# A change to a kernel

A Trainium2 kernel in raw Bass. Each change is traced through the code before it is run; then its result is given, and at the end why.

## The inputs

From the reference program:

~~~python
kernel_name = 'mk_xattn_ffn_d4_seqx_r8_13dc83'
~~~

The reference program's inputs, by name, type and shape:

~~~text
x: float32 [16, 64, 128]
ctx_1024: float32 [16, 64, 128]
mask_BxSxS2_ik0: int32 [16, 64, 64]
L0_ffn_ln_scale: float32 [128]
L0_ffn_ln_bias: float32 [128]
L0_ffn_attn_w: float32 [128, 128]
L0_ffn_attn_b: float32 [128]
L0_ffn_gate_w: float32 [8, 128]
L0_ffn_w1: float32 [8, 128, 512]
L0_ffn_b1: float32 [8, 512]
L0_ffn_w2: float32 [8, 512, 128]
L0_ffn_b2: float32 [8, 128]
L0_ffn_next_w: float32 [128, 128]
L0_ffn_next_b: float32 [128]
L1_xattn_Wq: float32 [128, 128]
L1_xattn_bq: float32 [128]
L1_xattn_Wk: float32 [128, 128]
L1_xattn_bk: float32 [128]
L1_xattn_Wv: float32 [128, 128]
L1_xattn_bv: float32 [128]
L1_xattn_Wo: float32 [128, 128]
L1_xattn_bo: float32 [128]
L1_ffn_w_gate: float32 [16, 128]
L1_ffn_w1_e: float32 [16, 64, 128]
L1_ffn_w3_e: float32 [16, 64, 128]
L1_ffn_w2_e: float32 [16, 128, 64]
L1_ffn_w1_s: float32 [128, 128]
L1_ffn_w3_s: float32 [128, 128]
L1_ffn_w2_s: float32 [128, 128]
L2_ffn_Wq: float32 [16, 128, 64]
L2_ffn_Wk: float32 [16, 128, 64]
L2_ffn_Wv: float32 [16, 8, 128, 64]
L2_ffn_Wo: float32 [16, 8, 64, 128]
L2_ffn_Wsel_v: float32 [16, 8, 128]
L2_ffn_Wsel_o: float32 [16, 8, 128]
L2_ffn_ln1_g: float32 [128]
L2_ffn_ln1_b: float32 [128]
L2_ffn_ln2_g: float32 [128]
L2_ffn_ln2_b: float32 [128]
L2_ffn_W1: float32 [128, 512]
L2_ffn_b1: float32 [512]
L2_ffn_W2: float32 [512, 128]
L2_ffn_b2: float32 [128]
L3_xattn_W_kv: float32 [128, 256]
L3_xattn_b_kv: float32 [256]
L3_xattn_W_q: float32 [128, 128]
L3_xattn_b_q: float32 [128]
L3_xattn_W_o: float32 [128, 128]
L3_xattn_b_o: float32 [128]
L3_ffn_Wg: float32 [128, 16]
L3_ffn_bg: float32 [16]
L3_ffn_w1: float32 [16, 128, 128]
L3_ffn_b1: float32 [16, 1]
L3_ffn_w2: float32 [16, 128, 128]
L3_ffn_b2: float32 [16, 1]
L3_ffn_w3: float32 [16, 128, 128]
L3_ffn_b3: float32 [16, 1]
~~~

## The kernel

This version passes the check below. Parts that the changes do not touch are left out, as marked.

~~~python
from contextlib import ExitStack
import concourse.bass as bass
from concourse import mybir
F32 = mybir.dt.float32
BF16 = mybir.dt.bfloat16
F32R = mybir.dt.float32r
I32 = mybir.dt.int32
ALU = mybir.AluOpType
ACT = mybir.ActivationFunctionType
AX = mybir.AxisListType
P = 128
T = 8
S = 64
TOK = 1024
# ... lines 15 to 18 left out
MASKED = -1.0e30
HIDDEN = -1.0e20 * 8.0 ** 0.5
COLS = dict(ln_scale=1, ln_bias=1, attn_b=1, b1_0=32, b2_0=8, bq1=1, bq1p=1, bk1=1, bk1p=1,
# ... lines 22 to 28 stand in the diff
def offsets(sizes):
    at, out = 0, {}
    for name, n in sizes.items():
        out[name] = (at, n)
        at += n
    return out, at
COL_AT, NCOL = offsets(COLS)
ROW_AT, NROW = offsets(ROWS)
CONST_AT, NCONST = offsets(CONSTS)
WB_AT, NWB = offsets(WB)
L0W = 2 * 4096 + 2 * 128
L1W = 3 * 9 * 128
L2W = 512 + 1024 + 1024
L3W = 3 * 16 * 128
L1_AT = 2 * L2W
L1_LAG = 2
TOP2_AT = [[0], [1], [2], [3], [4, 5], [], [], [6]]
L3_LAG = 3
STAGE = max(L0W, L1_AT + L1W, L3W)
ATT = {0: 0, 1: 1, 3: 2}
LN_ROWS = [0, 1, 0, 1, 0, 1, 0, 1, 1, 0, 1]
# ... lines 50 to 55 left out
def psum_plan():
# ... lines 57 to 59 left out
    def attention(i):
        for t in range(T + 1):
            if t < T:
                job(f"s{i}.{t}", 2, 1)
            if t >= 1:
                job(f"p{i}.{t - 1}")
# ... lines 66 to 108 left out
    for hp in range(HP):
# ... lines 110 to 148 left out
def build(nc, io):
    with ExitStack() as ctx:
        def sb(name, shape, dt=F32):
            return ctx.enter_context(nc.sbuf_tensor(name, shape, dt))
        def sb_twice(name, shape, count=1):
            with ExitStack() as scope:
                plain = [scope.enter_context(nc.sbuf_tensor(f"{name}{i}", shape, F32)) for i in range(count)]
            rounded = [sb(f"{name}{i}_r", shape, F32R) for i in range(count)]
            return plain, rounded
# ... lines 158 to 165 stand in the diff
        VX = [sb(f"VX{i}", [P, 2 * T, HP, 2, 9]) for i in range(2)]
        KT = sb("KT", [P, TOK])
# ... lines 168 to 175 stand in the diff
        rows = sb("rows_sb", [P, NROW])
        consts = sb("consts_sb", [P, NCONST])
        sel = sb("sel_sb", [96, NSEL, P], BF16)
        bmask = sb("bmask_sb", [P, 64 + 128 + 128], BF16)
        stats = sb("stats", [P, T, 6])
        meanvar = sb("meanvar", [P, T, 2])
        vareps = sb("vareps", [P, T])
        rstd = sb("rstd", [P, T])
        minus_half = sb("minus_half", [P, T])
        mx2 = sb("mx", [P, 2, 16])
        rsum2 = sb("rsum", [P, 2, 16])
        SC = sb("SC", [P, T, 16])
        small = sb("small", [P, 1024])
        G3 = sb("G3", [P, T, 96], BF16)
# ... lines 190 to 196 stand in the diff
        def col(name, i=0, n=1):
            at = COL_AT[name][0]
            return cols[:, at + i:at + i + n]
        def row(name):
            at, n = ROW_AT[name]
            return rows[:, at:at + n]
        def const(name):
            at, n = CONST_AT[name]
            return consts[:, at:at + n]
        def weight(name):
            at, n = WB_AT[name]
            return wb[:, at:at + n]
        def half(x, p):
            return x[:, 512 * p:512 * p + 512]
        def over(x, n, at=1):
            shape = list(x.shape)
            shape.insert(at, n)
            return x.unsqueeze(at).broadcast_to(shape)
        ident = const("ident")
# ... lines 216 to 218 left out
        w1_0 = stage[:, 0:4096].rearrange("p (t n) -> p t n", t=T)
        w2_0 = stage[:, 4096:8192].rearrange("p (t c n) -> p t c n", t=T, c=4)
        attn_w = stage[:, 8192:8320]
# ... lines 222 to 227 stand in the diff
        GVO = big[:, 0:2, :].rearrange("p a (t v g) -> p (a t) v g", t=4, v=2)
        YG = [big[:, 2, :], big[:, 3, :]]
        AT = [big[:, 4, :], big[:, 5, :]]
        ROTQ = XT[0][:, :]
        ROTK = ON[:, :, :].rearrange("p t n -> p (t n)")
        w_qkv_hi = [k[:, :, :, :].rearrange("p b h k -> p (b h k)")[:, 0:1536] for k in KX_r]
        w_qkv_lo = [stage_r[:, 1536 * i:1536 * (i + 1)] for i in range(2)]
        X2_hi = PT_r[1][:, :]
# ... lines 236 to 243 stand in the diff
        ld_x = sem("ld_x")
        ld_small = sem("ld_small")
        ld_ctxT = sem("ld_ctxT")
# ... lines 247 to 253 left out
        ld_l1 = sem("ld_l1")
        ld_qkv = [sem(f"ld_qkv{i}") for i in range(2)]
        ld_o = [sem(f"ld_o{i}") for i in range(2)]
        ld_l3 = sem("ld_l3")
# ... lines 258 to 272 left out
        at_exp = sem("at_exp")
        at_out = sem("at_out")
        x_added = sem("x_added")
# ... lines 276 to 281 stand in the diff
        qkv_lo = sem("qkv_lo")
        roped = sem("roped")
        v_ready = sem("v_ready")
# ... lines 285 to 299 left out
        def slot(name):
            return psum[:, slot_of[name], :]
        def take(pe, name):
            if read_before[name]:
                pe.wait_ge(slot_read[slot_of[name]], read_before[name])
            return slot(name)
        def full(name):
            return slot_full[slot_of[name]]
        def read(name):
            return slot_read[slot_of[name]]
        def wait_full(eng, name, banks=2):
            eng.wait_ge(slot_full[slot_of[name]], full_before[name] + banks)
        def wait_read(eng, name, reads=1):
            eng.wait_ge(slot_read[slot_of[name]], read_before[name] + reads)
        block = ctx.enter_context(nc.Block())
        @block.sync
        def _(sp):
# ... lines 317 to 325 left out
            sp.dma_start(stage[:, L1_AT:L1_AT + L1W], io["w_l1"]).then_inc(ld_l1, 16)
# ... lines 327 to 334 left out
            sp.dma_start(stage[:, 0:L3W], io["w_l3"]).then_inc(ld_l3, 16)
# ... lines 336 to 341 left out
        def _(pool):
            steps = [0]
            def settle(ins):
                steps[0] += 1
                ins.then_inc(pool_step, 1)
                pool.wait_ge(pool_step, steps[0])
            def rsqrt(l):
                for p in range(2):
                    q = slice(4 * p, 4 * p + 4)
                    pool.wait_ge(ln_var, 2 * l + p + 1)
                    pool.tensor_tensor(rstd[:, q], vareps[:, q], minus_half[:, q], ALU.pow).then_inc(ln_rstd, 1)
            def add_row(l, name):
                pool.wait_ge(xn_ready, 2 * l + 2)
                pool.tensor_tensor(X[:, :, :], X[:, :, :], over(row(name), T), ALU.add).then_inc(x_added, 1)
            def keys(i, t):
# ... lines 357 to 359 left out
                src = (ctxT if i == 0 else KT)[:, 128 * t:128 * t + 128].rearrange("p (b k) -> p b k", b=2)
                pool.tensor_tensor(KX[t % 2][:, :, :, :], over(src, H, 2),
                                   over(over(const("headof"), S, 2), 2, 1), ALU.mult).then_inc(kx_ready, 1)
# ... lines 363 to 374 left out
            pool.memset(G3[:, :, :], 0.0).then_inc(cleared, 1)
# ... lines 376 to 383 left out
            for p in range(2):
                q = slice(4 * p, 4 * p + 4)
                pool.wait_ge(nx_gelu, p + 1)
                pool.tensor_tensor(X[:, q, :], X[:, q, :], ON[:, q, :], ALU.add).then_inc(x_added, 1)
# ... lines 388 to 393 left out
            attention_keys(1)
            def split_qkv(hp):
                pool.wait_ge(qkv_hi, hp + 1)
# ... lines 397 to 405 stand in the diff
                wait_read(pool, f"{'qk'[m]}a.{hp}")
                wait_read(pool, f"{'qk'[m]}b.{hp}")
                dst, rot = (QT[:, :], ROTQ) if m == 0 else (KT[:, :], ROTK)
                pool.tensor_tensor(dst, dst, rot, ALU.add).then_inc(roped, 1)
            def mix_values(hp, t):
# ... lines 411 to 416 left out
                pool.tensor_tensor(V2[:, t, :, :], yb[:, :, 0, :], yb[:, :, 1, :], ALU.add).then_inc(v_ready, 1)
            def divide(hp):
                pool.wait_ge(s_recip, hp + 1)
                pb = PB[:, hp % 2, :].rearrange("p (g k) -> p g k", g=16)
                pool.tensor_tensor(pb, pb, over(rsum2[:, hp % 2, :], 64, 2), ALU.mult).then_inc(s_norm, 1)
# ... lines 422 to 436 left out
            pool.tensor_tensor(XN[0][:, :, :], XN[0][:, :, :], over(row("b2_2"), T), ALU.add).then_inc(y1_ready, 1)
# ... lines 438 to 446 left out
        def _(act):
# ... lines 448 to 457 left out
            def columns(n, scale=None, bias=None):
                for p in range(2):
                    wait_full(act, f"x.{n}", p + 1)
                    out, src = half(XT[n % 2], p), half(slot(f"x.{n}"), p)
                    if scale is None:
# ... lines 463 to 470 stand in the diff
                            .then_inc(at_exp, 1)
                    if t >= 1:
                        u = t - 1
                        if u >= 2:
                            act.wait_ge(acc_full, ACC_COUNT[f"att{i}"] + u - 1)
                        for p in range(2):
                            wait_full(act, f"p{i}.{u}", p + 1)
                            act.activation(half(PT[u % 2], p), half(slot(f"p{i}.{u}"), p), ACT.Copy)\
                                .then_inc(read(f"p{i}.{u}"), 1)
            def out_columns(i):
                for p in range(2):
                    wait_full(act, f"ot{i}", p + 1)
                    act.activation(half(OC, p), half(slot(f"ot{i}"), p), ACT.Copy).then_inc(read(f"ot{i}"), 1)
            def gate_columns(name, out):
                wait_full(act, name, 1)
                act.activation(out, slot(name)[0:96, 0:512].bitcast(BF16), ACT.Copy).then_inc(read(name), 1)
# ... lines 487 to 490 left out
            for p in range(2):
                wait_full(act, "xa", p + 1)
                act.activation(half(XAT, p), half(slot("xa"), p), ACT.Identity, bias=col("attn_b"))\
                    .then_inc(read("xa"), 1)
            act.wait_ge(vx_ready, 1)
            for t in range(T):
# ... lines 497 to 499 left out
                for c in range(4):
                    f = slice(128 * c, 128 * c + 128)
                    ins = act.activation(big[:, 2 + t % 2, f], slot(f"h.{t}")[:, f], ACT.Gelu,
                                         bias=col("b1_0", 4 * t + c))
                ins.then_inc(read(f"h.{t}"), 1)
            for p in range(2):
                q = slice(4 * p, 4 * p + 4)
# ... lines 507 to 518 stand in the diff
            for c in range(9):
                if c >= 2:
                    wait_read(act, f"U.{c - 2}")
                for p in range(2):
                    wait_full(act, f"G.{c}", p + 1)
                    act.activation(half(SG[c % 2], p), half(slot(f"G.{c}"), p), ACT.Silu)\
# ... lines 525 to 535 stand in the diff
            columns(5)
            wait_read(act, "x.5", 2)
            act.activation(X2_hi, XT[1][:, :], ACT.Copy).then_inc(x2_hi, 1)
            for g in range(2):
                wait_full(act, f"gs.{g}")
                act.activation(big[:, g, :], slot(f"gs.{g}"), ACT.Sigmoid).then_inc(read(f"gs.{g}"), 1)
            def numerators(hp):
                wait_read(act, f"s.{hp}")
                act.activation(PB[:, hp % 2, :], PB[:, hp % 2, :], ACT.Exp, scale=64.0 ** -0.5).then_inc(s_exp, 1)
            numerators(0)
            for hp in range(HP):
                for p in range(2):
                    wait_full(act, f"pt.{hp}", p + 1)
                    act.activation(half(PT[0], p), half(slot(f"pt.{hp}"), p), ACT.Copy).then_inc(read(f"pt.{hp}"), 1)
# ... lines 550 to 553 left out
                for b in range(2):
                    wait_full(act, f"o.{hp}", b + 1)
                    act.activation(OC[:, :].rearrange("p (t b q) -> p t b q", t=T, b=2)[:, :, b, :],
                                   half(slot(f"o.{hp}"), b).rearrange("p (t q) -> p t q", t=T), ACT.Copy)\
                        .then_inc(read(f"o.{hp}"), 1)
# ... lines 559 to 562 left out
            for p in range(2):
                wait_full(act, "k3", p + 1)
                act.activation(half(KT, p), half(slot("k3"), p), ACT.Identity, bias=col("bk3"))\
                    .then_inc(read("k3"), 1)
            columns(6, col("ln1_g"), col("ln1_b"))
            for c in range(4):
                wait_full(act, f"f.{c}")
                act.activation(big[:, c, :], slot(f"f.{c}"), ACT.Relu, bias=col("b1_2", c)).then_inc(read(f"f.{c}"), 1)
            columns(7)
            for p in range(2):
# ... lines 573 to 584 stand in the diff
                               bias=row(f"b{m}_3")[:, e:e + 1]).then_inc(read(name), 1)
            act.wait_ge(l3_shift, 1)
            act.activation(small[:, 0:128], small[:, 0:128], ACT.Exp).then_inc(l3_exp, 1)
# ... lines 588 to 595 left out
        def _(dve):
            steps = [0]
            def settle(ins):
                steps[0] += 1
                ins.then_inc(dve_step, 1)
                dve.wait_ge(dve_step, steps[0])
            def norm(l, src, wait=None):
                dst = XN[LN_ROWS[l]]
                for p in range(2):
# ... lines 605 to 613 left out
                    dve.tensor_scalar(vareps[:, q], meanvar[:, q, 1], EPS, None, ALU.add).then_inc(ln_var, 1)
                for p in range(2):
                    dve.wait_ge(ln_rstd, 2 * l + p + 1)
                    for t in range(4 * p, 4 * p + 4):
                        ins = dve.tensor_scalar(dst[:, t, :], src[:, t, :], meanvar[:, t, 0:1], rstd[:, t:t + 1],
# ... lines 619 to 626 stand in the diff
                        if t >= 3:
                            wait_full(dve, f"p{i}.{t - 3}")
                        sc = slot(name).rearrange("p (h k) -> p h k", h=H)
                        m = mx2[:, t % 2, :]
                        settle(dve.tensor_reduce(m, sc, AX.X, ALU.max))
                        dve.tensor_tensor(PB[:, t % 3, :].rearrange("p (h k) -> p h k", h=H), sc,
                                          over(m, S, 2), ALU.subtract).then_inc(read(name), 1)
                    if t >= 2:
                        u = t - 2
                        dve.wait_ge(acc_full, ACC_COUNT[f"att{i}"] + u + 1)
                        o = ACC[:, 512 * (u % 2):512 * (u % 2) + 144].rearrange("p (h d) -> p h d", h=H)
                        r = rsum2[:, u % 2, :]
                        settle(dve.reciprocal(r, o[:, :, 8]))
                        dve.tensor_tensor(ON[:, u, :].rearrange("p (h d) -> p h d", h=H), o[:, :, 0:8],
                                          over(r, 8, 2), ALU.mult).then_inc(at_out, 1)
                        if i == 0:
                            dve.wait_ge(at_out, u + 1)
                            ins = dve.tensor_tensor(X[:, u, :], X[:, u, :], ON[:, u, :], ALU.add)
                if i == 0:
                    settle(ins)
            def values(i, bias, v):
                for n in range(2):
                    name = f"v{i}.{n}"
                    for m in range(2):
                        wait_full(dve, name, m + 1)
                        for j in range(2):
                            rows_j = slice(64 * j, 64 * j + 64)
                            dve.tensor_tensor(
# ... lines 655 to 657 left out
                                ALU.add).then_inc(read(name), 1)
            def rope1(a, b, bias_a, bias_b, out, done):
                for p in range(2):
                    wait_full(dve, a, p + 1)
                    v = lambda x: half(x, p).rearrange("p (b k) -> p b k", k=S)
                    dve.scalar_tensor_tensor(out=v(out), in0=v(slot(a)), scalar=bias_a, in1=over(const("cos1"), 8),
                                             op0=ALU.add, op1=ALU.mult).then_inc(read(a), 1)
                    wait_full(dve, b, p + 1)
                    dve.scalar_tensor_tensor(out=v(PB[:, 0, :]), in0=v(slot(b)), scalar=bias_b,
                                             in1=over(const("sin1"), 8), op0=ALU.add, op1=ALU.mult)\
                        .then_inc(read(b), 1)
                    wait_read(dve, b, p + 1)
                    dve.tensor_tensor(half(out, p), half(out, p), half(PB[:, 0, :], p), ALU.add).then_inc(done, 1)
            def add_out(name):
                for p in range(2):
                    q = slice(4 * p, 4 * p + 4)
                    wait_full(dve, name, p + 1)
                    dve.tensor_tensor(X[:, q, :], X[:, q, :], half(slot(name), p).rearrange("p (t n) -> p t n", t=4),
                                      ALU.add).then_inc(read(name), 1)
                wait_read(dve, name, 2)
            def three_parts(gates, dst, n, rest):
                settle(dve.tensor_copy(dst(0), gates))
                settle(dve.tensor_tensor(rest, gates, dst(0), ALU.subtract))
                settle(dve.tensor_copy(dst(1), rest))
                settle(dve.tensor_tensor(rest, rest, dst(1), ALU.subtract))
                dve.tensor_copy(dst(2), rest).then_inc(gates_ready, 1)
            def ranks(v, n, lt, work, work2, out):
                a, b = over(v, n, 2), over(v, n, 3)
                settle(dve.tensor_tensor(work, a, b, ALU.is_equal))
                settle(dve.tensor_tensor(work, work, over(lt, T), ALU.mult))
                settle(dve.tensor_tensor(work2, a, b, ALU.is_gt))
                settle(dve.tensor_tensor(work, work, work2, ALU.add))
                settle(dve.tensor_reduce(out, work, AX.X, ALU.add))
# ... lines 691 to 706 left out
            dve.tensor_scalar(maskB[:, :, :], maskI, 0.0, HIDDEN, ALU.is_equal, ALU.mult).then_inc(mask_ready, 1)
            for p in range(2):
                dve.wait_ge(acc_full, ACC_COUNT["eo"] + 4 * p + 4)
                dve.tensor_tensor(half(OC, p).rearrange("p (t n) -> p t n", t=4),
                                  half(ACC, p).rearrange("p (t n) -> p t n", t=4),
                                  over(col("b2_0", 4 * p, 4), P, 2), ALU.add).then_inc(acc_read, 1)
            for p in range(2):
                q = slice(4 * p, 4 * p + 4)
                wait_full(dve, "nx", p + 1)
                dve.tensor_tensor(ON[:, q, :], half(slot("nx"), p).rearrange("p (t n) -> p t n", t=4),
# ... lines 717 to 748 stand in the diff
            settle(dve.tensor_tensor(pairs[:, :, 5:6], s4[:, :, 0:1], s4[:, :, 3:4], ALU.add))
            settle(dve.tensor_reduce(small[:, 192:224], pairs, AX.X, ALU.max))
            ranks(gsum, 4, const("lt4").rearrange("p (a b) -> p a b", a=4), w4[0], w4[1], grank)
            settle(dve.tensor_scalar(grank, grank, 2.0, 2.0, ALU.is_lt, ALU.mult))
            settle(dve.tensor_scalar(grank, grank, -2.0, None, ALU.add))
# ... lines 754 to 767 stand in the diff
                if L1_LAG <= c < 8 + L1_LAG:
                    gated(c - L1_LAG)
            dve.wait_ge(acc_full, ACC_COUNT["l1"] + 9)
            settle(dve.tensor_tensor(X[:, :, :], X[:, :, :], ACC.rearrange("p (t n) -> p t n", t=T), ALU.add))
            norm(5, X)
            wait_full(dve, "s2")
            s2 = slot("s2").rearrange("p (t k) -> p t k", t=T)
            p2 = PB[:, 0, :].rearrange("p (t k) -> p t k", t=T)
            settle(dve.tensor_reduce(mx[:, 0:8], s2, AX.X, ALU.max))
            dve.tensor_tensor(p2, s2, over(mx[:, 0:8], P, 2), ALU.subtract).then_inc(read("s2"), 1)
# ... lines 778 to 780 left out
            for t in range(T):
# ... lines 782 to 784 left out
                if t % 4 == 3:
                    ins.then_inc(read("o2"), 1)
            wait_read(dve, "o2", 2)
            norm(6, X)
            def rope2_product(hp, k):
# ... lines 790 to 794 left out
                dst = ((QT[:, :], ROTQ), (KT[:, :], ROTK))[m][n]
                v = lambda x: x.rearrange("p (b k) -> p b k", k=S)
                dve.tensor_tensor(v(dst), v(slot(name)), over(const(("cos2", "sin2")[n]), 16), ALU.mult)\
                    .then_inc(read(name), 1)
# ... lines 799 to 802 left out
            def top2(hp, part):
                s2 = GVO[:, :, :, 16 * hp:16 * hp + 16].rearrange("p t v (j e) -> p (t v) j e", j=2)
                src, out = (s2, first) if part < 3 else (left, eq)
                prefer = over(over(const("prefer"), 2), 2 * T)
# ... lines 807 to 819 left out
                if part == 6:
                    if hp >= 2:
                        wait_full(dve, f"gt2.{hp // 2 - 1}", 1)
                    at = 48 * (hp % 2)
                    three_parts(GVO[:, :, 1, 16 * hp:16 * hp + 16],
                                lambda i: G3[:, :, at + 16 * i:at + 16 * i + 16], 16, rest2)
            def shifted(hp):
# ... lines 827 to 832 left out
                dve.tensor_tensor(PB[:, hp % 2, :].rearrange("p (g k) -> p g k", g=16), sc,
                                  over(mx2[:, hp % 2, :], S, 2), ALU.subtract).then_inc(read(name), 1)
# ... lines 835 to 841 left out
            def gate_values(hp, t):
# ... lines 843 to 846 left out
                dve.tensor_tensor(YG[t % 2].rearrange("p (g v) -> p g v", v=64),
                                  slot(name).rearrange("p (g v) -> p g v", v=64),
                                  over(GVO[:, t, 0, 16 * hp:16 * hp + 16], 64, 2), ALU.mult)\
                    .then_inc(read(name), 1)
            def gate_outputs(hp, e):
# ... lines 852 to 858 left out
                dve.tensor_tensor(AT[e % 2], OC[:, :], slot(name), ALU.mult).then_inc(read(name), 1)
            dve.wait_ge(x2_hi, 1)
            dve.tensor_tensor(X2_lo, XT[1][:, :], X2_hi.bitcast(F32), ALU.subtract).then_inc(x2_lo, 1)
# ... lines 862 to 895 left out
            for p in range(2):
                q = slice(4 * p, 4 * p + 4)
                dve.wait_ge(acc_full, ACC_COUNT["ff"] + p + 1)
                ins = dve.tensor_tensor(XN[0][:, q, :], XN[0][:, q, :],
                                        half(ACC, p).rearrange("p (t n) -> p t n", t=4), ALU.add)
            settle(ins)
            norm(8, XN[0])
            settle(dve.tensor_tensor(XN[1][:, :, :], XN[1][:, :, :], over(row("ln2_g"), T), ALU.mult))
# ... lines 904 to 910 stand in the diff
            logits = small[:, 0:128]
            by_batch = logits.rearrange("p (b k) -> p b k", b=2)
            work = small[:, 128:256]
            rowgate = small[:, 256:384].rearrange("p (t e) -> p t e", t=T)
# ... lines 915 to 921 stand in the diff
            dve.tensor_tensor(by_batch, by_batch, over(mx[:, 0:2], S, 2), ALU.subtract).then_inc(l3_shift, 1)
            dve.wait_ge(l3_exp, 1)
            settle(dve.tensor_reduce(rsum[:, 0:2], by_batch, AX.X, ALU.add))
# ... lines 925 to 930 stand in the diff
                settle(ins)
                for b in range(2):
# ... lines 933 to 940 stand in the diff
            three_parts(rowgate, lambda i: G3[:, :, 16 * i:16 * i + 16], 16, rest)
            dve.wait_ge(gates_ready, 10)
# ... lines 943 to 948 stand in the diff
                    dve.wait_ge(acc_full, ACC_COUNT["l3"] + e - 1)
                dve.tensor_tensor(A3[e % 2], A2[e % 4], slot(f"E3.{e}"), ALU.mult)\
                    .then_inc(read(f"E3.{e}"), 1)
            dve.wait_ge(acc_full, ACC_COUNT["l3"] + 16)
            for t in range(T):
                ins = dve.scalar_tensor_tensor(out=X[:, t, :], in0=ACC[:, 128 * t:128 * t + 128],
                                               scalar=outbias[:, t:t + 1], in1=X[:, t, :], op0=ALU.add, op1=ALU.add)
            ins.then_inc(x_final, 1)
        @block.tensor
        def _(pe):
            def done(ins, name):
                ins.then_inc(full(name), 1)
            def rows_to_columns(n, src=None):
# ... lines 962 to 964 left out
                for t in range(T):
                    if t % 4 == 0:
                        pe.wait_ge(xn_ready, 2 * l + t // 4 + 1)
                    ins = pe.transpose(s[:, 128 * t:128 * t + 128], XN[LN_ROWS[l]][:, t, :], ident)
                    if t % 4 == 3:
                        done(ins, name)
            def project(name, w, x, wait=None):
                s = take(pe, name)
                for p in range(2):
# ... lines 974 to 979 stand in the diff
                s = take(pe, name)
                for t in range(T):
# ... lines 982 to 998 left out
            def attention(i, q, wait_q, mask, v):
                for t in range(T + 2):
                    if t < T:
                        name = f"s{i}.{t}"
                        wait_q(t // 4)
                        pe.wait_ge(kx_ready, 8 * ATT[i] + t + 1)
                        s = take(pe, name)
                        for n in range(2):
                            out = half(s, n)
                            if mask is not None:
                                pe.matmul(out, identb, over(mask(t), 8), start=True, stop=True)
                            for bb in range(2):
                                tok = 128 * t + 64 * bb
                                ins = pe.matmul(out[64 * bb:64 * bb + 64, :], q[:, tok:tok + 64],
                                                KX[t % 2][:, bb, 8 * n:8 * n + 8, :],
                                                start=mask is None, stop=True, skip_group_check=True)
                            done(ins, name)
                    if 1 <= t <= T:
                        u = t - 1
                        name = f"p{i}.{u}"
                        pe.wait_ge(at_exp, 8 * ATT[i] + u + 1 + (i == 3))
                        s = take(pe, name)
                        for hp in range(HP):
                            c = slice(128 * hp, 128 * hp + 128)
                            ins = pe.transpose(s[:, c], PB[:, u % 3, c], ident)
                            if hp % 4 == 3:
                                done(ins, name)
                    if t >= 2:
                        u = t - 2
                        if u == 0:
                            v[1]()
                        wait_read(pe, f"p{i}.{u}", 2)
                        if u >= 2:
                            pe.wait_ge(at_out, 8 * ATT[i] + u - 1)
                        for hp in range(HP):
                            for bb in range(2):
                                at = 512 * (u % 2) + 18 * hp
                                ins = pe.matmul(ACC[64 * bb:64 * bb + 64, at:at + 18],
                                                PT[u % 2][:, 128 * hp + 64 * bb:128 * hp + 64 * bb + 64],
                                                VX[v[0]][:, 2 * u + bb, hp, :, :], start=True, stop=True)
                        ins.then_inc(acc_full, 1)
            def attention_out(i, w):
# ... lines 1041 to 1047 left out
                project_rows(f"out{i}", OC, w, lambda p: wait_read(pe, name, p + 1))
# ... lines 1049 to 1057 left out
            def accumulate(x, w, first, last):
                for t in range(T):
                    ins = pe.matmul(ACC[:, 128 * t:128 * t + 128], x[:, 128 * t:128 * t + 128], w,
                                    start=first and t % 4 == 0, stop=True, skip_group_check=True)
                ins.then_inc(acc_full, 1)
            pe.wait_ge(ld_small, 48)
            rows_to_columns(0)
            attention(0, XT[0], lambda p: wait_read(pe, "x.0", p + 1), lambda t: causal,
# ... lines 1066 to 1098 left out
            project_rows("nx", OC, next_w, lambda p: pe.wait_ge(acc_read, p + 1))
            rows_to_columns(2)
            project("qa", weight("wq1"), XT[0], columns_there(2))
            project("qb", weight("wq1p"), XT[0])
            attention(1, QT, lambda p: pe.wait_ge(q_ready, p + 1), None, (1, lambda: wait_read(pe, "v1.1", 4)))
            attention_out(1, weight("wo1"))
            rows_to_columns(3)
            s = take(pe, "rt")
            wait_read(pe, "x.3", 2)
            for t in range(T):
# ... lines 1109 to 1120 stand in the diff
                    wait_read(pe, "gt1")
                if L1_LAG <= c < 8 + L1_LAG:
                    expand(f"E1.{c - L1_LAG}", SEL_DUO + c - L1_LAG, GT)
# ... lines 1124 to 1130 stand in the diff
                wait_read(pe, "x.4", p + 1)
                pe.matmul(half(s, p), identb, over(blocks, 4), start=True, stop=True, skip_group_check=True)
                for t in range(4 * p, 4 * p + 4):
                    c = slice(128 * t, 128 * t + 128)
                    ins = pe.matmul(s[:, c], XT[0][:, c], ctxT[:, c], start=False, stop=True,
                                    skip_group_check=True)
                done(ins, "s2")
# ... lines 1138 to 1154 left out
            for g in range(2):
                s = take(pe, f"gs.{g}")
                wait_read(pe, "x.5", 2)
                for t in range(4):
                    ins = pe.matmul(s[:, 256 * t:256 * t + 256],
                                    XT[1][:, 128 * (4 * g + t):128 * (4 * g + t) + 128], weight("wsel"),
# ... lines 1161 to 1178 stand in the diff
                pe.wait_ge(roped, 2 * hp + 2)
                for t in range(T):
                    for b in range(2):
# ... lines 1182 to 1273 left out
            attention(3, QT, lambda p: wait_read(pe, "q3", p + 1), lambda t: maskB[:, t, :],
# ... lines 1275 to 1277 left out
            s = take(pe, "lg")
            wait_read(pe, "x.8", 2)
            for t in range(T):
# ... lines 1281 to 1294 stand in the diff
                    done(pe.transpose(s[:, 0:128], small[:, 0:128], ident), "vt")
                    pe.wait_ge(gates_ready, 10)
                    gate_columns("gt3", lambda t: G3[:, t, :])
                    wait_read(pe, "gt3")
                if L3_LAG <= e < 16 + L3_LAG:
                    expand(f"E3.{e - L3_LAG}", SEL_ONE + e - L3_LAG, GT)
                u = e - L3_LAG - 1
# ... lines 1302 to 1304 left out
def kernel(**inputs):
# ... lines 1306 to 1321 left out
        return np.concatenate([parts[n] for n in sizes], 1)
# ... lines 1323 to 1371 left out
    sign1 = np.where(d % 8 < 4, -1, 1)[:, None]
    inv2 = (f32(10000.0) ** (-np.arange(16, dtype=f32) / f32(16)))[d % 16]
    ang2 = (inv2[:, None] * s[None]).astype(f32)
    turned = (d % 64 < 32)[:, None]
    sign2 = np.where(d % 32 < 16, -1, 1)[:, None]
    lower = lambda n: np.tile(np.tri(n, n, -1).reshape(1, n * n), (P, 1))
# ... lines 1378 to 1384 stand in the diff
    bmask[:, 64:192] = np.where(d[None] // 64 == d[:, None] // 64, 0, MASKED)
    bmask[:, 192:320] = np.eye(P)
    arrays["bmask"] = bmask.astype(ml_dtypes.bfloat16)
    sel = np.zeros((96, NSEL, P), f32)
    for part in range(3):
        for half in range(2):
            to = slice(64 * half, 64 * half + 64)
# ... lines 1392 to 1408 left out
~~~

## The check

Each version is built for the chip and then run in the instruction-level simulator with its race detector on. The run must end, and the outputs must be finite and agree with the reference within bounds. A version can fail by a data race, a semaphore race, a deadlock, NaN or inf, wrong values, a read of memory that it has not written, or a refusal by the build. The simulator fills memory that was never written with NaN and refuses most reads of bytes that still belong to an earlier tile. The race detector takes semaphore waits and drains, with what follows from them, as order. Queue order serves between TensorE's matmuls and transposes, except in the row-tile case below; on another engine it does not order a compute instruction's write after an earlier compute instruction's read, whatever the distance. It also counts as data races, when nothing orders them, two engines on one PSUM bank and 32-partition quadrant, reads included; two matmuls from different row tiles of one tiling mode into one bank and quadrant; and two Pool instructions in which different Q7 cores both read or both write the same 16 partitions, the cores being counted from each operand's start partition. A wait on an engine's compute instruction covers its earlier compute instructions. Most reads of SBUF or PSUM bytes last written under another tensor's name are refused, padding included.

## Change 1, to the kernel above

~~~diff
--- before.py
+++ after.py
@@ -22,7 +22,7 @@
             bk3=1, bq3=1, ln1_g=1, ln1_b=1, b1_2=4, bg=1)
 ROWS = dict(next_b=128, bv1=128, bo1=128, ln1_gr=128, ln1_br=128, b2_2=128, ln2_g=128, ln2_b=128,
             bv3=128, bo3=128, b1_3=16, b2_3=16, b3_3=16)
-CONSTS = dict(ident=128, cos1=64, sin1=64, cos2=64, sin2=64, lt4=16, lt16=256, prefer=8, headof=16)
+CONSTS = dict(ident=128, cos1=64, sin1=64, cos2=64, sin2=64, lt4=16, prefer=8, headof=16)
 WB = dict(wq1=128, wq1p=128, wk1=128, wk1p=128, wv1=128, wo1=128, wk3=128, wv3=128, wq3=128, wo3=128,
           w_gate=16, wsel=256, W1=512, W2=512, wg_pad=240)
 SEL_PAIR, SEL_DUO, SEL_ONE, NSEL = 0, 16, 24, 40
@@ -158,8 +158,8 @@
         def sem(name):
             return ctx.enter_context(nc.semaphore(name))
         X = sb("X", [P, T, P])
-        XN = [sb(f"XN{i}", [P, T, P]) for i in range(2)]
-        XT = [sb(f"XT{i}", [P, TOK]) for i in range(2)]
+        XN, XN_r = sb_twice("XN", [P, T, P], 2)
+        XT, XT_r = sb_twice("XT", [P, TOK], 2)
         ctxT = sb("ctxT_sb", [P, TOK])
         (ctxR,), (ctxR_r,) = sb_twice("ctxR_sb", [P, T, P])
         KX, KX_r = sb_twice("KX", [P, 2, H, S], 2)
@@ -168,8 +168,8 @@
         QT = sb("QT", [P, TOK])
         PB = sb("PB", [P, 3, TOK])
         PT, PT_r = sb_twice("PT", [P, TOK], 2)
-        ON = sb("ON", [P, T, P])
-        OC = sb("OC", [P, TOK])
+        (ON,), (ON_r,) = sb_twice("ON", [P, T, P])
+        (OC,), (OC_r,) = sb_twice("OC", [P, TOK])
         (stage,), (stage_r,) = sb_twice("stage", [P, STAGE])
         wb = sb("wb_sb", [P, NWB])
         cols = sb("cols_sb", [P, NCOL])
@@ -190,7 +190,7 @@
         GT = sb("GT", [96, TOK], BF16)
         GTh = sb("GTh", [96, 4, TOK], BF16)
         maskB = sb("maskB", [P, T, S], BF16)
-        big = sb("big", [P, 6, TOK])
+        (big,), (big_r,) = sb_twice("big", [P, 6, TOK])
         psum = ctx.enter_context(nc.psum_tensor("psum", [P, 4, 1024], F32))
         ACC = psum[:, 3, :]
         mx, rsum = mx2[:, 0, :], rsum2[:, 0, :]
@@ -222,6 +222,11 @@
         next_w = stage[:, 8320:8448]
         XAT = big[:, 5, :]
         SG = [QT[:, :], KT[:, :]]
+        HID = [KX[i // 2][:, i % 2, :, :].rearrange("p h k -> p (h k)") for i in range(4)]
+        X_hi, X_lo = PT_r[0][:, :], PT_r[1][:, :]
+        w_l1_lo = stage_r[:, L1_AT:L1_AT + L1W].rearrange("p (m c n) -> p m c n", m=3, c=9)
+        w_l1_hi = [big_r[:, 2 * m:2 * m + 2, :].rearrange("p a n -> p (a n)")[:, 0:9 * 128]
+                   .rearrange("p (c n) -> p c n", c=9) for m in range(2)]
         w_l1 = stage[:, L1_AT:L1_AT + L1W].rearrange("p (m c n) -> p m c n", m=3, c=9)
         w_qkv = [stage[:, 1536 * i:1536 * (i + 1)] for i in range(2)]
         w_o = [stage[:, 3072 + 1024 * i:3072 + 1024 * (i + 1)] for i in range(2)]
@@ -236,8 +241,12 @@
         X2_lo = ctxR_r[:, :, :].rearrange("p t n -> p (t n)")
         V2 = XN[1][:, :, :].rearrange("p t (j v) -> p t j v", j=2)
         w_l3 = stage[:, 0:L3W].rearrange("p (m e n) -> p m e n", m=3, e=16)
+        w_l3_lo = stage_r[:, 0:L3W].rearrange("p (m e n) -> p m e n", m=3, e=16)
+        w_l3_hi = [big_r[:, 2 * m:2 * m + 2, :].rearrange("p a (e n) -> p (a e) n", n=P) for m in range(2)]
         A1 = [PB[:, i, :] for i in range(2)]
-        A2 = [big[:, i, :] for i in range(4)]
+        A1_hi = [XN_r[1][:, :, :].rearrange("p t n -> p (t n)"), OC_r[:, :]]
+        A1_lo = [ON_r[:, :, :].rearrange("p t n -> p (t n)"), XT_r[1][:, :]]
+        A2 = HID
         A3 = [big[:, 4 + i, :] for i in range(2)]
         ctxV = big[:, 0, :].rearrange("p (b h d) -> p b h d", b=2 * T, h=HP)
         maskI = big[:, 1, 0:512].bitcast(I32).rearrange("p (t k) -> p t k", t=T)
@@ -276,6 +285,9 @@
         mask_ready = sem("mask_ready")
         nx_gelu = sem("nx_gelu")
         gates_ready = sem("gates_ready")
+        ff_hi = sem("ff_hi")
+        ff_lo = sem("ff_lo")
+        a1_parts = sem("a1_parts")
         x2_hi = sem("x2_hi")
         x2_lo = sem("x2_lo")
         qkv_hi = sem("qkv_hi")
@@ -397,9 +409,9 @@
                 pool.tensor_tensor(w_qkv_lo[hp % 2], w_qkv[hp % 2], w_qkv_hi[hp % 2].bitcast(F32), ALU.subtract)\
                     .then_inc(qkv_lo, 1)
             rsqrt(4)
+            rsqrt(5)
             split_qkv(0)
             split_qkv(1)
-            rsqrt(5)
             rsqrt(6)
             add_row(6, "ln2_b")
             def rope2_sum(hp, m):
@@ -463,8 +475,12 @@
                         act.activation(out, src, ACT.Copy).then_inc(read(f"x.{n}"), 1)
                     else:
                         act.activation(out, src, ACT.Identity, scale=scale, bias=bias).then_inc(read(f"x.{n}"), 1)
-            def attention(i):
+            def upper(dst, src):
+                act.activation(dst, src, ACT.Copy).then_inc(ff_hi, 1)
+            def attention(i, upper_parts=()):
                 for t in range(T + 1):
+                    if upper_parts and 3 <= t < 3 + len(upper_parts):
+                        upper(*upper_parts[t - 3])
                     if t < T:
                         wait_read(act, f"s{i}.{t}")
                         act.activation(PB[:, t % 3, :], PB[:, t % 3, :], ACT.Exp, scale=8.0 ** -0.5)\
@@ -507,12 +523,15 @@
                 wait_read(act, "nx", p + 1)
                 act.activation(ON[:, q, :], ON[:, q, :], ACT.Gelu).then_inc(nx_gelu, 1)
             columns(2)
-            attention(1)
+            act.wait_ge(ld_l1, 16)
+            attention(1, [(w_l1_hi[m], w_l1[:, m]) for m in range(2)])
             out_columns(1)
             def split_qkv(hp):
                 act.wait_ge(ld_qkv[hp % 2], 16 * (hp // 2 + 1))
                 act.activation(w_qkv_hi[hp % 2], w_qkv[hp % 2], ACT.Copy).then_inc(qkv_hi, 1)
             columns(3)
+            wait_read(act, "x.3", 2)
+            upper(X_hi, XT[1][:, :])
             wait_full(act, "rt", 1)
             act.activation(SC[:, :, :], slot("rt")[:, 0:128].rearrange("p (t e) -> p t e", t=T),
                            ACT.Sigmoid).then_inc(read("rt"), 1)
@@ -525,11 +544,11 @@
                         .then_inc(read(f"G.{c}"), 1)
                 if c == L1_LAG:
                     gate_columns("gt1", GT[:, :])
-                if c in (6, 7):
-                    split_qkv(c - 6)
             columns(4)
+            split_qkv(0)
             wait_read(act, "s2")
             act.activation(PB[:, 0, :], PB[:, 0, :], ACT.Exp, scale=128.0 ** -0.5).then_inc(at_exp, 1)
+            split_qkv(1)
             for p in range(2):
                 wait_full(act, "p2", p + 1)
                 act.activation(half(PT[0], p), half(slot("p2"), p), ACT.Copy).then_inc(read("p2"), 1)
@@ -573,12 +592,18 @@
                 wait_full(act, "q3", p + 1)
                 act.activation(half(QT, p), half(slot("q3"), p), ACT.Identity, bias=col("bq3"))\
                     .then_inc(read("q3"), 1)
-            attention(3)
+            act.wait_ge(ld_l3, 16)
+            attention(3, [(w_l3_hi[m][:, 8 * n:8 * n + 8, :], w_l3[:, m, 8 * n:8 * n + 8, :])
+                          for m in range(2) for n in range(2)])
             out_columns(3)
             columns(8)
+            wait_read(act, "x.8", 2)
+            upper(X_hi, XT[0][:, :])
             def relu(m, e):
                 name = f"h{m}.{e}"
                 wait_full(act, name)
+                if m == 1 and e >= 2:
+                    act.wait_ge(a1_parts, e - 1)
                 if m == 2 and e >= 4:
                     wait_read(act, f"E3.{e - 4}")
                 act.activation(A1[e % 2] if m == 1 else A2[e % 4], slot(name), ACT.Relu,
@@ -619,8 +644,13 @@
                                                 ALU.subtract, ALU.mult)
                     ins.then_inc(xn_ready, 1)
                 dve.wait_ge(xn_ready, 2 * l + 2)
-            def attention(i):
+            def lower(dst, src, hi, n):
+                dve.wait_ge(ff_hi, n)
+                dve.tensor_tensor(dst, src, hi.bitcast(F32), ALU.subtract).then_inc(ff_lo, 1)
+            def attention(i, lower_parts=()):
                 for t in range(T + 2):
+                    if lower_parts and 4 <= t < 4 + len(lower_parts):
+                        lower(*lower_parts[t - 4])
                     if t < T:
                         name = f"s{i}.{t}"
                         wait_full(dve, name)
@@ -717,32 +747,32 @@
                                   over(row("next_b"), 4), ALU.add).then_inc(read("nx"), 1)
             norm(3, X, lambda t: dve.wait_ge(x_added, t // 4 + 1))
             rope1("qa", "qb", col("bq1"), col("bq1p"), QT, q_ready)
-            attention(1)
+            attention(1, [(w_l1_lo[:, m], w_l1[:, m], w_l1_hi[m], m + 1) for m in range(2)])
             dve.wait_ge(x_added, 3)
             add_out("out1")
             norm(4, X)
+            lower(X_lo, XT[1][:, :], X_hi, 3)
             wait_read(dve, "rt")
             s4 = SC[:, :, :].rearrange("p t (g e) -> p (t g) e", g=4)
             pairs = small[:, 0:192].rearrange("p (g n) -> p g n", n=6)
             gsum = small[:, 192:224].rearrange("p (t g) -> p t g", t=T)
             grank = small[:, 224:256].rearrange("p (t g) -> p t g", t=T)
             masked = small[:, 256:384].rearrange("p (t e) -> p t e", t=T)
-            erank = small[:, 384:512].rearrange("p (t e) -> p t e", t=T)
+            gates = small[:, 384:512].rearrange("p (t e) -> p t e", t=T)
+            best4 = small[:, 520:584].rearrange("p (t n) -> p t n", t=T)
             wsum = small[:, 512:520]
             rest = small[:, 640:768].rearrange("p (t e) -> p t e", t=T)
             w4 = [small[:, 768 + 128 * i:896 + 128 * i].rearrange("p (t a b) -> p t a b", t=T, a=4) for i in range(2)]
-            w16 = [big[:, 4:6, :], PB[:, 0:2, :]]
-            w16 = [w.rearrange("p a (t x y) -> p (a t) x y", t=4, x=16) for w in w16]
             def hidden(c):
                 wait_read(dve, f"G.{c}", 2)
                 wait_full(dve, f"U.{c}")
                 if c >= 4:
                     dve.wait_ge(acc_full, ACC_COUNT["l1"] + c - 3)
-                dve.tensor_tensor(big[:, c % 4, :], SG[c % 2], slot(f"U.{c}"), ALU.mult).then_inc(read(f"U.{c}"), 1)
+                dve.tensor_tensor(HID[c % 4], SG[c % 2], slot(f"U.{c}"), ALU.mult).then_inc(read(f"U.{c}"), 1)
             def gated(c):
                 wait_full(dve, f"E1.{c}")
                 wait_read(dve, f"U.{c}")
-                dve.tensor_tensor(big[:, c % 4, :], big[:, c % 4, :], slot(f"E1.{c}"), ALU.mult)\
+                dve.tensor_tensor(HID[c % 4], HID[c % 4], slot(f"E1.{c}"), ALU.mult)\
                     .then_inc(read(f"E1.{c}"), 1)
             dve.tensor_tensor(pairs[:, :, 0:3], s4[:, :, 0:3], s4[:, :, 1:4], ALU.add)
             dve.tensor_tensor(pairs[:, :, 3:5], s4[:, :, 0:2], s4[:, :, 2:4], ALU.add)
@@ -754,14 +784,20 @@
             settle(dve.tensor_tensor(masked.rearrange("p t (g e) -> p (t g) e", g=4), s4,
                                      over(small[:, 224:256], 4, 2), ALU.add))
             hidden(0)
-            ranks(masked, 16, const("lt16").rearrange("p (a b) -> p a b", a=16), w16[0], w16[1], erank)
-            settle(dve.scalar_tensor_tensor(out=erank, in0=erank, scalar=4.0, in1=SC[:, :, :],
+            for t in range(T):
+                ins = dve.max(best4[:, t, :], masked[:, t, :])
+            settle(ins)
+            settle(dve.memset(best4[:, :, 4:8], 9.0))
+            for t in range(T):
+                ins = dve.match_replace(gates[:, t, :], best4[:, t, :], masked[:, t, :], -9.0)
+            settle(ins)
+            settle(dve.scalar_tensor_tensor(out=gates, in0=gates, scalar=-5.0, in1=SC[:, :, :],
                                             op0=ALU.is_lt, op1=ALU.mult))
-            settle(dve.tensor_reduce(wsum, erank, AX.X, ALU.add))
+            settle(dve.tensor_reduce(wsum, gates, AX.X, ALU.add))
             settle(dve.tensor_scalar(wsum, wsum, 1e-6, None, ALU.add))
             settle(dve.reciprocal(wsum, wsum))
-            settle(dve.tensor_tensor(erank, erank, over(wsum, 16, 2), ALU.mult))
-            three_parts(erank, lambda i: G3[:, :, 16 * i:16 * i + 16], 16, rest)
+            settle(dve.tensor_tensor(gates, gates, over(wsum, 16, 2), ALU.mult))
+            three_parts(gates, lambda i: G3[:, :, 16 * i:16 * i + 16], 16, rest)
             for c in range(1, 9 + L1_LAG):
                 if c < 9:
                     hidden(c)
@@ -904,7 +940,8 @@
             dve.wait_ge(x_added, 4)
             settle(dve.tensor_tensor(X[:, :, :], X[:, :, :], XN[1][:, :, :], ALU.add))
             norm(9, X)
-            attention(3)
+            attention(3, [(w_l3_lo[:, m, 8 * n:8 * n + 8, :], w_l3[:, m, 8 * n:8 * n + 8, :],
+                           w_l3_hi[m][:, 8 * n:8 * n + 8, :], 4 + 2 * m + n) for m in range(2) for n in range(2)])
             dve.wait_ge(x_added, 5)
             add_out("out3")
             norm(10, X)
@@ -915,7 +952,15 @@
             best8 = small[:, 384:400]
             outbias = small[:, 400:408]
             rest = small[:, 512:640].rearrange("p (t e) -> p t e", t=T)
+            lower(X_lo, XT[0][:, :], X_hi, 8)
             wait_full(dve, "lg", 1)
+            def first_parts(e):
+                wait_read(dve, f"h1.{e}")
+                if e >= 2:
+                    wait_full(dve, f"h2.{e - 2}")
+                settle(dve.tensor_copy(A1_hi[e % 2], A1[e % 2]))
+                dve.tensor_tensor(A1_lo[e % 2], A1[e % 2], A1_hi[e % 2].bitcast(F32), ALU.subtract)\
+                    .then_inc(a1_parts, 1)
             dve.tensor_scalar(logits, slot("lg")[:, 0:128], col("bg"), None, ALU.add).then_inc(read("lg"), 1)
             wait_read(dve, "lg")
             settle(dve.tensor_reduce(mx[:, 0:2], by_batch, AX.X, ALU.max))
@@ -925,6 +970,7 @@
             settle(dve.reciprocal(rsum[:, 0:2], rsum[:, 0:2]))
             settle(dve.tensor_tensor(by_batch, by_batch, over(rsum[:, 0:2], S, 2), ALU.mult))
             settle(dve.tensor_copy(work, logits))
+            first_parts(0)
             for k in range(4):
                 for b in range(2):
                     ins = dve.max(best8[:, 8 * b:8 * b + 8], work[:, 64 * b:64 * b + 64])
@@ -933,8 +979,11 @@
                     w = work[:, 64 * b:64 * b + 64]
                     ins = dve.match_replace(w, best8[:, 8 * b:8 * b + 8], w, -1.0)
                 settle(ins)
+                if k == 1:
+                    first_parts(1)
             dve.scalar_tensor_tensor(out=logits, in0=work, scalar=0.0, in1=logits, op0=ALU.is_lt, op1=ALU.mult)\
                 .then_inc(l3_val, 1)
+            first_parts(2)
             wait_full(dve, "vt", 1)
             dve.tensor_copy(small[:, 256:384], slot("vt")[:, 0:128]).then_inc(read("vt"), 1)
             wait_read(dve, "vt")
@@ -943,6 +992,8 @@
             settle(dve.tensor_tensor(rest, rowgate, over(row("b3_3"), T), ALU.mult))
             settle(dve.tensor_reduce(outbias, rest, AX.X, ALU.add))
             for e in range(16):
+                if e + L3_LAG < 16:
+                    first_parts(e + L3_LAG)
                 wait_read(dve, f"h2.{e}")
                 wait_full(dve, f"E3.{e}")
                 if e >= 2:
@@ -974,6 +1025,16 @@
                     if wait is not None:
                         wait(p)
                     done(pe.matmul(half(s, p), w, half(x, p), start=True, stop=True), name)
+            def in_parts(out, w, x):
+                pe.matmul(out, w[1], x[0], start=True, stop=True, skip_group_check=True)
+                pe.matmul(out, w[0], x[1], start=False, stop=True, skip_group_check=True)
+                return pe.matmul(out, w[0], x[0], start=False, stop=True, skip_group_check=True)
+            def columns_of(parts, at, n):
+                return [x[:, at:at + n] for x in parts]
+            def project_parts(name, w, x):
+                s = take(pe, name)
+                for p in range(2):
+                    done(in_parts(half(s, p), w, columns_of(x, 512 * p, 512)), name)
             def columns_there(n):
                 return lambda p: wait_read(pe, f"x.{n}", p + 1)
             def project_rows(name, x, w, wait=None):
@@ -1109,12 +1170,12 @@
                 ins = pe.matmul(s[:, 16 * t:16 * t + 16], XT[1][:, 128 * t:128 * t + 128], weight("w_gate"),
                                 start=True, stop=True)
             done(ins, "rt")
-            pe.wait_ge(ld_l1, 16)
+            pe.wait_ge(ff_lo, 3)
             pe.wait_ge(ld_sel, 16)
             for c in range(9 + L1_LAG + 1):
                 if c < 9:
-                    project(f"G.{c}", w_l1[:, 0, c, :], XT[1])
-                    project(f"U.{c}", w_l1[:, 1, c, :], XT[1])
+                    for m in range(2):
+                        project_parts(f"{'GU'[m]}.{c}", (w_l1_hi[m][:, c, :], w_l1_lo[:, m, c, :]), (X_hi, X_lo))
                 if c == L1_LAG:
                     pe.wait_ge(gates_ready, 1)
                     gate_columns("gt1", lambda t: G3[:, t, :])
@@ -1124,7 +1185,7 @@
                 u = c - L1_LAG - 1
                 if u >= 0:
                     wait_read(pe, f"E1.{u}" if u < 8 else "U.8")
-                    accumulate(big[:, u % 4, :], w_l1[:, 2, u, :], u == 0, u == 8)
+                    accumulate(HID[u % 4], w_l1[:, 2, u, :], u == 0, u == 8)
             rows_to_columns(4)
             s = take(pe, "s2")
             for p in range(2):
@@ -1161,18 +1222,9 @@
                                     start=True, stop=True)
                     if t % 2 == 1:
                         done(ins, f"gs.{g}")
-            def in_parts(out, w, x):
-                pe.matmul(out, w[1], x[0], start=True, stop=True, skip_group_check=True)
-                pe.matmul(out, w[0], x[1], start=False, stop=True, skip_group_check=True)
-                return pe.matmul(out, w[0], x[0], start=False, stop=True, skip_group_check=True)
-            def columns_of(parts, at, n):
-                return [x[:, at:at + n] for x in parts]
             def rope2_job(hp, k):
-                name = f"{'qk'[k // 2]}{'ab'[k % 2]}.{hp}"
-                s = take(pe, name)
-                w = columns_of((w_qkv_hi[hp % 2], w_qkv_lo[hp % 2]), 128 * k, 128)
-                for p in range(2):
-                    done(in_parts(half(s, p), w, columns_of((X2_hi, X2_lo), 512 * p, 512)), name)
+                project_parts(f"{'qk'[k // 2]}{'ab'[k % 2]}.{hp}",
+                              columns_of((w_qkv_hi[hp % 2], w_qkv_lo[hp % 2]), 128 * k, 128), (X2_hi, X2_lo))
             def scores2(hp):
                 name = f"s.{hp}"
                 s = take(pe, name)
@@ -1281,14 +1333,15 @@
                 ins = pe.matmul(s[:, 0:128], weight("wg_pad")[:, 112 - 16 * t:240 - 16 * t],
                                 XT[0][:, 128 * t:128 * t + 128], start=t == 0, stop=t == T - 1)
             done(ins, "lg")
-            pe.wait_ge(ld_l3, 16)
-            project("h1.0", w_l3[:, 0, 0, :], XT[0])
+            pe.wait_ge(ff_lo, 8)
+            w3 = lambda m, e: (w_l3_hi[m][:, e, :], w_l3_lo[:, m, e, :])
+            project_parts("h1.0", w3(0, 0), (X_hi, X_lo))
             for e in range(16 + L3_LAG + 1):
                 if e < 15:
-                    project(f"h1.{e + 1}", w_l3[:, 0, e + 1, :], XT[0])
+                    project_parts(f"h1.{e + 1}", w3(0, e + 1), (X_hi, X_lo))
                 if e < 16:
-                    wait_read(pe, f"h1.{e}")
-                    project(f"h2.{e}", w_l3[:, 1, e, :], A1[e % 2])
+                    pe.wait_ge(a1_parts, e + 1)
+                    project_parts(f"h2.{e}", w3(1, e), (A1_hi[e % 2], A1_lo[e % 2]))
                 if e == L3_LAG:
                     s = take(pe, "vt")
                     pe.wait_ge(l3_val, 1)
@@ -1378,7 +1431,7 @@
     arrays["consts"] = pack(CONSTS, dict(
         ident=np.eye(P), cos1=np.cos(ang1), sin1=np.sin(ang1) * sign1,
         cos2=np.where(turned, np.cos(ang2), 1), sin2=np.where(turned, np.sin(ang2) * sign2, 0),
-        lt4=lower(4), lt16=lower(16), prefer=np.tile(8 - np.arange(8), (P, 1)),
+        lt4=lower(4), prefer=np.tile(8 - np.arange(8), (P, 1)),
         headof=(d[:, None] // 8 == np.arange(H)[None]))).astype(f32)
     bmask = np.zeros((P, 320), f32)
     bmask[:, 0:64] = np.where(s[None] <= (d % 64)[:, None], 0, MASKED)
~~~

### Trace

1. Hunk by hunk.
- CONSTS and the packed arrays: `lt16` goes.
- `XN`, `XT`, `ON`, `OC` and `big` gain F32R twins.
- New views: `HID` (over `KX`), `X_hi`/`X_lo` (over `PT_r`), `w_l1_hi`/`w_l3_hi` (over `big_r`), `w_l1_lo`/`w_l3_lo` (over `stage_r`), `A1_hi`/`A1_lo` (over `XN_r[1]`, `OC_r`, `ON_r`, `XT_r[1]`), and `A2 = HID`.
- Semaphores `ff_hi`, `ff_lo`, `a1_parts` appear.
- Pool: `rsqrt(5)` moves ahead of `split_qkv(0)`.
- ACT: `upper` inside attention 1 and 3, after columns 3 and 8; `split_qkv` moves behind `columns(4)`; `relu` waits on `a1_parts`.
- DVE: `lower`; layer 1 hidden in `HID`; expert choice by `max`/`match_replace`; `first_parts` in layer 3.
- PE: three-matmul products, `ff_lo` waits for `ld_l1`/`ld_l3`, `a1_parts` wait before `h2.e`.

2. Space. Each twin is allocated after the plain tensors' scope closes, so it reuses their bytes; the total falls by the 1 KiB of `lt16`. STAGE = max(8448, 5120+3456, 6144) = 8576 is unchanged.

3. `ff_hi` and `ff_lo` counts. ACT increments `ff_hi` to 1, 2 (attention 1), 3 (`X_hi`), 4 to 7 (attention 3), 8 (`X_hi`). `lower` waits 1, 2; 3; `4 + 2 * m + n` = 4..7; 8. PE waits `ff_lo` 3 and 8. All agree, and each semaphore has one incrementing engine.

4. Can `lower` in attention 1 block? ACT issues `upper` at t=3 before `wait_read(act, "s1.3")`; DVE waits for it at t=4, after it subtracted s1.3. At t=5 DVE needs ACT's t=4 copy, which comes before ACT's wait on s1.4. No cycle. In attention 3 ACT copies at t=3..6 and DVE subtracts at t=4..7, with the same one-trip lead.

5. Are the bytes of `w_l1_hi` free? m=0 covers `big[0]` and 128 columns of `big[1]`, m=1 `big[2]` and 128 of `big[3]`. `maskI` in `big[1]` is read by DVE before attention 1, and ACT has waited on DVE's s1 reads by t=3. Layer 0's hidden tiles in `big[2]`, `big[3]` were consumed before "nx", which ACT's earlier waits cover. The in-place `lower` into `stage_r` reads plain `w_l1`, after ACT's read (`ff_hi`) and, through ACT, after the load (`act.wait_ge(ld_l1, 16)`). `w_l1[:, 2]` stays under the plain name and PE reads it so.

6. `HID` over `KX`. Attention 1's last reads of KX precede "out1", for which DVE waits in `add_out`. After layer 1, ACT rewrites `KX_r[0]` in `split_qkv(0)`. Could that hit an unread `HID[0]`? `columns(4)` waits for x.4, which PE issues after every `accumulate(HID[u % 4], ...)`. The old place at c = 6, 7 would have collided; the move removes that. Pool's `split_qkv(0)` waits `qkv_hi`, which now follows norm 5, so `rsqrt(5)` had to come first, and it does.

7. `X_hi`/`X_lo` over PT: out_columns(1) on ACT and add_out on DVE both follow PE's last PT reads. The later `PT[0]` write waits for "p2", behind the G and U products; `X2_hi` on `PT_r[1]` waits for x.5.

8. Expert choice in layer 1. `best4` is small[520:584], beside `wsum` 512:520 and below `rest` at 640. The top four of 16 are kept, slots 4..7 become 9.0, which matches nothing, and replaced entries are -9.0; masked ones are at about -2, so `is_lt -5` selects exactly four. Every dependent pair has a `settle`.

9. Layer 3 buffers. `relu(1, e)` for e≥2 waits `a1_parts` ≥ e-1, which is `first_parts(e-2)` done, so `A1[e % 2]` is free. `first_parts(e)` waits `h2.{e-2}` full, so `A1_hi`/`A1_lo` are free. The pairs are safe for space; the order of calls remains.

10. Order of `first_parts` on DVE. `first_parts(0)` stands before the k loop, `first_parts(1)` at k == 1, `first_parts(2)` right after the `l3_val` increment. The next line is `wait_full(dve, "vt", 1)`. `first_parts(3)` is first reached in `for e in range(16): if e + L3_LAG < 16: first_parts(e + L3_LAG)` at e=0, behind that wait. With `L3_LAG = 3`, `a1_parts` is therefore at most 3 until "vt" is full.

11. PE side by hand.
- e=0: h1.1, then `pe.wait_ge(a1_parts, 1)`, h2.0.
- e=1: h1.2, wait 2, h2.1.
- e=2: h1.3, wait 3, h2.2.
- e=3: h1.4, then `pe.wait_ge(a1_parts, e + 1)` = 4, and only after h2.3 comes `if e == L3_LAG:` with `take(pe, "vt")`, `pe.wait_ge(l3_val, 1)` and the transpose that fills "vt".

So is there any other way to the fourth increment? `a1_parts` is a new name, incremented only in `first_parts`; unchanged left-out lines cannot name it. Could "vt" look full by another increment? Its threshold includes vt's own increment on its slot, and only PE makes these, in its own order, with PE standing before h2.3. No.

12. The cycle: PE waits for `a1_parts` ≥ 4; DVE owes it after "vt"; PE owes "vt" after that wait. The old code had `wait_read(pe, f"h1.{e}")` here, served by ACT, so DVE could stand at "vt" meanwhile. Now nothing releases either engine. It does not depend on timing: at every schedule PE is stopped at e=3 at the latest.

13. Remaining places. `w_l3_hi` fills `big_r[0:4]`, whose ff tiles were consumed before norm 8. `A1_hi[0]` on `XN_r[1]` follows DVE's settled read and x.7's transposes; `OC_r` and `ON_r` follow the out3 products. The SP waits before `ld_l3` are in left-out lines, so their order against attention 3 stays unseen.

14. Weighing. Nothing in layers 1 and 2 shows an unordered access or an illegal operand. The certain fault is the PE/DVE cycle in layer 3 around h2.3 and "vt". The forecast is that the run stops there without ending.

Verdict before the run: it deadlocks (chance of passing: 3 in 100).

### Result

The version deadlocked.

~~~text
DeadlockException: Deadlock detected!
simulate(): machine quiescent with 15 timeline(s) still parked — deadlock:
  Core 0: DVE waits for PE, PE waits for DVE.
  Core 0: DVE is stuck at I-3017 (TensorCopy, kernel.py:988): slot_full1 (Sem119) is 205 and must be >= 206. PE I-7013 (Matmult, kernel.py:1348) would add 1, but comes 8 instructions after I-7004, where PE is stuck; 26 m
~~~

## Trying a fix

Steps 10 to 12 found this cycle. DVE's TensorCopy needs `slot_full1` at 206, which is "vt"; PE, parked at I-7004, would add the missing one at I-7013, eight instructions later. The repair must supply the fourth `a1_parts` before DVE waits for "vt", leaving PE's slot order alone.

~~~diff
--- before.py
+++ after.py
@@ -985,4 +985,5 @@
                 .then_inc(l3_val, 1)
             first_parts(2)
+            first_parts(L3_LAG)
             wait_full(dve, "vt", 1)
             dve.tensor_copy(small[:, 256:384], slot("vt")[:, 0:128]).then_inc(read("vt"), 1)
@@ -993,5 +994,5 @@
             settle(dve.tensor_reduce(outbias, rest, AX.X, ALU.add))
             for e in range(16):
-                if e + L3_LAG < 16:
+                if 0 < e < 16 - L3_LAG:
                     first_parts(e + L3_LAG)
                 wait_read(dve, f"h2.{e}")
~~~

The call for 3 needs h1.3, issued at PE's e=2, and h2.1, both ahead of "vt", so PE passes h2.3 and fills "vt". The loop then makes 4 to 15, for 16 increments in all; call 4 needs only E3.0 before it, which PE issues at e=3. Buffers and space are unchanged. ACT's left-out order likely fits, since PE formerly waited for h1.3's read before "vt". A race or wrong value behind the stop is the remaining risk. Chance of passing: 87 in 100.

The patched version passed the check.

The pass confirms that the cycle is gone in the simulator; the patched version was not run on a chip. The patch cures it, adding no wait: one `first_parts` call moves ahead of the "vt" wait, and 4 to 15 keep their places. Nothing of the change is given up. "call 4 needs only E3.0 before it" is false: it also needs "vt", h2.0's read, h1.4's read and h2.2. ACT's left-out order was a guess.

## Why change 1 failed

The rule comes from the code: each engine takes its stream in order, and a wait holds whatever follows it. Before the change, ACT's read of h1.3 let PE go on to "vt", so DVE, with `l3_val` already raised, could stand at its "vt" wait meanwhile. The Trainium skill's page Debugging Trainium Hangs lists unsatisfiable semaphore waits as a cause of hangs, so a chip would hang too (not run).

The trace in hindsight. The forecast was right. Steps 10 to 12 decided it and hold. The result settles this cycle, and DVE's place at the "vt" copy.

Step 13 is false in "x.7's transposes". `LN_ROWS[10]` is 1, so `norm(10, X)` writes `XN[1]` again and the transposes for x.8 read it last. The reuse as `A1_hi[0]` is still ordered, because `first_parts(0)` waits on h1.0, which PE issues after x.8.

Step 13 left the SP waits before `ld_l3` open as unseen. The patched version's pass answers them for the simulator only. Step 6's link from x.4 to norm 5 rests partly on left-out lines.

To carry over. When a wait served by one engine is replaced by a counter that another engine raises, count how many increments that engine issues before each of its own blocking waits, and compare with what its partner needs before it can serve that wait.
